# A change to a kernel

A Trainium2 kernel in Tile for eight cores. Each change is traced through the code before it is run; then its result is given, and at the end why.

## The inputs

From the reference program:

~~~python
kernel_name = 'mk_macaron_d1_jaxref_r8_df00b2'
~~~

The reference program's inputs, by name, type and shape, before any split over the cores:

~~~text
L0_attn_x: bfloat16 [4, 512, 128]
L0_attn_Wq: bfloat16 [128, 128]
L0_attn_Wk: bfloat16 [128, 128]
L0_attn_Wv: bfloat16 [128, 128]
L0_ffn_ln1_g: bfloat16 [128]
L0_ffn_ln1_b: bfloat16 [128]
L0_ffn_ln2_g: bfloat16 [128]
L0_ffn_ln2_b: bfloat16 [128]
L0_ffn_wq: bfloat16 [128, 128]
L0_ffn_bq: bfloat16 [128]
L0_ffn_wk: bfloat16 [128, 128]
L0_ffn_bk: bfloat16 [128]
L0_ffn_wv: bfloat16 [128, 128]
L0_ffn_bv: bfloat16 [128]
L0_ffn_wo: bfloat16 [128, 128]
L0_ffn_bo: bfloat16 [128]
L0_ffn_gate_w: bfloat16 [128, 8]
L0_ffn_gate_b: bfloat16 [8]
L0_ffn_w1: bfloat16 [8, 128, 512]
L0_ffn_b1: bfloat16 [8, 512]
L0_ffn_w2: bfloat16 [8, 512, 128]
L0_ffn_b2: bfloat16 [8, 128]
~~~

## The kernel

This version passes the check below.

~~~python
import math
import concourse.bass as bass
from concourse import mybir
from concourse.libnrt import (
    TRN2_NUM_CORES_PER_NODE as NODE,
    PhysicalAddress,
    get_dma_mask_from_physical,
    logical_to_physical_core_id,
)
from concourse.kernels.custom_comms.operand import DstId, remote_transfer
F32 = mybir.dt.float32
F16 = mybir.dt.float16
BF = mybir.dt.bfloat16
I32 = mybir.dt.int32
U32 = mybir.dt.uint32
A = mybir.ActivationFunctionType
O = mybir.AluOpType
X = mybir.AxisListType.X
EPS = 1e-5
SH = 0.25
NEG = -30000.0
C1 = 35.0
RMAX, RMIN = 1e30, 1e-30
TINY = 1e-37
W2 = 8
ISQ8 = 1.0 / math.sqrt(8.0)
ISQ128 = 1.0 / math.sqrt(128.0)
NE = 8
E = mybir.EngineType
def input_shard_spec():
    return {}
def _arms(tc, engines):
    for arm in tc.SwitchCoreId(engines, n=2 * NODE):
        yield arm, arm.logical % 8
def _send(cc, arm, rank, sem, src, dst, n_eng):
    base = arm.logical - arm.logical % 8
    pd = logical_to_physical_core_id(base + rank, arm.node_id_4, trn_type="TRN2")
    m = get_dma_mask_from_physical(arm.pa.phys, pd)
    es = [e for e in range(16) if m >> e & 1][:n_eng]
    assert len(es) == n_eng
    pa = PhysicalAddress.from_phys(pd)
    cc.remote_dma_fused(
        [
            remote_transfer(
                dst_ids=[DstId(rid=pa.rid, pnc=pa.pnc)],
                dma_engine_mask=sum(1 << e for e in es),
                remote_sem=sem.sem,
                src=src,
                dst=dst,
            )
        ]
    )
QC = [0, 2]
PH = [[0, 1], [2, 3]]
class Kern:
    def __init__(self, tc, ins, out, cp, wp, ps_s, ps_m, ps_v):
        self.tc, self.nc, self.ins, self.out = tc, tc.nc, ins, out
        self.cp, self.wp, self.ps_s, self.ps_m, self.ps_v = cp, wp, ps_s, ps_m, ps_v
    def mps(self, shape, dt=F32):
        return self.ps_m.tile(shape, dt, tag="m", name="m")
    def load(self):
        nc, tc, cp, ins = self.nc, self.tc, self.cp, self.ins
        p = lambda n: ins["L0_ffn_" + n]
        w = {n: cp.tile([128, 128], BF, name=n) for n in ("wk", "wq", "wv", "wo", "Wq", "Wk", "Wv")}
        self.w = w
        self.vb = cp.tile([128, 8], BF, name="vb")
        self.gw = cp.tile([128, 8], BF, name="gw")
        self.row = cp.tile([1, 128 + 8], BF, name="row")
        o = 0
        self.b1b = [cp.tile([128, 2048], BF, name=f"b1b{i}") for i in range(2)]
        self.b2n = cp.tile([8, 128], BF, name="b2n")
        self.bor, o = self.row[:, o : o + 128], o + 128
        self.gbr = self.row[:, o : o + 8]
        self.w1 = [cp.tile([128, 4, 512], BF, name=f"w1{i}") for i in range(2)]
        self.w2 = cp.tile([128, 8, 4, 128], BF, name="w2")
        one = lambda ap: ap.rearrange("(o n) -> o n", o=1)
        col = lambda eng, i, n: eng.dma_start(out=self.vb[:, i : i + 1], in_=p(n)[:].rearrange("(p o) -> p o", o=1))
        xd = ins["L0_attn_x"]
        S, G = nc.sync, nc.gpsimd
        col(G, 2, "ln2_g")
        col(G, 3, "ln2_b")
        for arm, r in _arms(tc, [mybir.EngineType.SP]):
            h = r & 1
            for i, b in enumerate((h, 1 - h, 2 + h, 3 - h)):
                S.dma_start(out=self.xb[i][:], in_=xd[r // 2, b * 128 : b * 128 + 128, :])
                if i == 0:
                    col(S, 0, "ln1_g")
                    col(S, 1, "ln1_b")
                    col(S, 4, "bq")
                    S.dma_start(out=w["wk"][:], in_=p("wk")[:, :])
                    S.dma_start(out=w["wq"][:], in_=p("wq")[:, :])
        S.dma_start(out=w["wv"][:], in_=p("wv")[:, :])
        for i in range(2):
            S.dma_start(out=self.w1[i][:], in_=p("w1")[4 * i : 4 * i + 4, :, :].rearrange("e h f -> h e f"))
            S.dma_start(out=self.b1b[i][:], in_=one(p("b1")[4 * i : 4 * i + 4, :].flatten()).to_broadcast([128, 2048]))
        S.dma_start(out=w["wo"][:], in_=p("wo")[:, :])
        col(S, 5, "bv")
        S.dma_start(out=self.bor, in_=one(p("bo")[:]))
        S.dma_start(out=self.gw[:], in_=p("gate_w")[:, :])
        S.dma_start(out=self.gbr, in_=one(p("gate_b")[:]))
        S.dma_start(out=self.w2[:], in_=p("w2")[:, :, :].rearrange("e (p c) h -> p e c h", c=4))
        S.dma_start(out=self.b2n[:], in_=p("b2")[:, :])
        for n in ("Wq", "Wk", "Wv"):
            S.dma_start(out=w[n][:], in_=ins["L0_attn_" + n][:, :])
    def consts(self):
        nc, tc, cp = self.nc, self.tc, self.cp
        G, V = nc.gpsimd, nc.vector
        nc.scalar.preload_act_table_set("natural_log_exp_and_others")
        mk = cp.tile([128, 4, 4], F16, name="mk")
        G.memset(mk[:], 1.0)
        G.affine_select(out=mk[:], in_=mk[:], compare_op=O.is_ge, fill=0.0, base=0, pattern=[[-8, 4], [-32, 4]], channel_multiplier=1)
        G.affine_select(out=mk[:], in_=mk[:], compare_op=O.is_ge, fill=0.0, base=7, pattern=[[8, 4], [32, 4]], channel_multiplier=-1)
        self.ident = cp.tile([128, 128], F16, name="ident")
        G.memset(self.ident[:], 1.0)
        G.affine_select(out=self.ident[:], in_=self.ident[:], compare_op=O.is_equal, fill=0.0, base=0, pattern=[[-1, 128]], channel_multiplier=1)
        self.warm = cp.tile([128, 512], F16, name="warm")
        V.memset(self.warm[:], 0.0)
        self.eps = cp.tile([128, 2], F32, name="epst")
        V.memset(self.eps[:, 0:1], EPS)
        V.memset(self.eps[:, 1:2], EPS * EPS)
        self.mc1 = cp.tile([128, 1], F32, name="mc1")
        V.memset(self.mc1[:], -C1)
        self.mh2 = cp.tile([128, 4], F32, name="mh2")
        V.memset(self.mh2[:], -0.5)
        self.one1 = cp.tile([1, 128], F16, name="one1")
        V.memset(self.one1[:], 1.0)
        self.onesh = cp.tile([1, 128], F16, name="onesh")
        V.memset(self.onesh[:], 1.0 / (128.0 * SH))
        self.R = cp.tile([128, 68], F32, name="R")
        V.memset(self.R[:], 1.0)
        self.vaug = [[cp.tile([128, 8, 2, 9], F16, name=f"vaug{f}{c}") for c in range(4)] for f in range(2)]
        self.vaug2 = [cp.tile([128, 129], F16, name=f"vaug2{c}") for c in range(4)]
        for c in range(4):
            V.memset(self.vaug[0][c][:], 1.0)
        self.vec = cp.tile([128, 6], F32, name="vec")
        self.g1, self.b1, self.g2, self.b2, self.bq, self.bv = (self.vec[:, i : i + 1] for i in range(6))
        self.M = cp.tile([128, 16, 128], F16, name="M")
        self.mk = mk
    def masks(self, gs):
        for g in gs:
            self.nc.vector.tensor_copy(self.M[:, 4 * g : 4 * g + 4, :], self.mk[:, :, g].unsqueeze(2).to_broadcast([128, 4, 128]))
    def consts1(self):
        G = self.nc.gpsimd
        self.nc.vector.tensor_copy(self.vec[:, 0:2], self.vb[:, 0:2])
        G.tensor_copy(self.vec[:, 4:5], self.vb[:, 4:5])
    def consts2(self):
        nc, tc, cp = self.nc, self.tc, self.cp
        G, V = nc.gpsimd, nc.vector
        G.tensor_copy(self.vec[:, 2:4], self.vb[:, 2:4])
        self.identb = cp.tile([128, 128], BF, name="identb")
        G.tensor_copy(self.identb[:], self.ident[:])
        self.iot = cp.tile([128, 8], F32, name="iot")
        G.iota(self.iot[:], pattern=[[1, 8]], base=0, channel_multiplier=0, allow_small_or_imprecise_dtypes=True)
        self.mask0 = cp.tile([128, 2, 2, 128], F16, name="mask0")
        G.memset(self.mask0[:], 0.0)
        for i in range(2):
            G.affine_select(out=self.mask0[:, i, i, :], in_=self.mask0[:, i, i, :], compare_op=O.is_ge, fill=NEG, base=0, pattern=[[1, 128]], channel_multiplier=-1)
        for arm, r in _arms(tc, [mybir.EngineType.Pool]):
            h = r & 1
            G.memset(self.mask0[:, 0, 1, :], NEG if h else 0.0)
            G.memset(self.mask0[:, 1, 0, :], 0.0 if h else NEG)
        for c in range(4):
            G.memset(self.vaug2[c][:], 1.0)
            G.memset(self.vaug[1][c][:], 1.0)
    def fill(self, t, rhs, k):
        for _ in range(k if t else 0):
            self.nc.tensor.matmul(t[:, 0, 0:128], lhsT=self.warm[:, 0:128], rhs=rhs, start=True, stop=True)
    def warm_up(self, k):
        for i in range(k):
            n = 2 if i == k - 1 or not i else 1
            self.nc.tensor.matmul(self.V[:, 0:n, :], lhsT=self.warm[:, 0:128], rhs=self.warm[:, 0 : n * 160], start=True, stop=True, skip_group_check=True)
    def prep_attn2(self):
        nc, cp = self.nc, self.cp
        t = self.mps([128, 2, 128], BF)
        nc.tensor.transpose(t[:, 0, :], self.w["Wq"][:], self.identb[:])
        nc.tensor.transpose(t[:, 1, :], self.w["Wk"][:], self.identb[:])
        wt = cp.tile([128, 2, 128], BF, name="wqkT")
        nc.vector.tensor_copy(wt[:], t[:])
        a = self.mps([128, 128])
        nc.tensor.matmul(a[:], lhsT=wt[:, 0, :], rhs=wt[:, 1, :], start=True, stop=True)
        self.A2 = cp.tile([128, 128], F16, name="A2")
        nc.vector.tensor_scalar(self.A2[:], a[:], ISQ128, None, op0=O.mult)
    def prep_out(self):
        nc, cp = self.nc, self.cp
        b = self.mps([1, 128])
        nc.tensor.matmul(b[:], lhsT=self.vb[:, 5:6], rhs=self.w["wo"][:], start=True, stop=False)
        nc.tensor.matmul(b[:], lhsT=self.one1[:, 0:1], rhs=self.bor, start=False, stop=True)
        self.bo2 = cp.tile([1, 128], F16, name="bo2")
        nc.vector.tensor_copy(self.bo2[:], b[:])
    def prep_moe(self):
        nc, cp = self.nc, self.cp
        d = cp.tile([128, 1], F32, name="dcol")
        nc.gpsimd.tensor_scalar(d[:], self.b2, 1.0 / SH, None, op0=O.mult)
        nc.gpsimd.tensor_tensor(d[:], d[:], self.g2, op=O.subtract)
        nc.gpsimd.tensor_scalar(d[:], d[:], 1.0 / 128.0, None, op0=O.mult)
        D = cp.tile([128, 128], F16, name="Dm")
        nc.gpsimd.tensor_scalar(D[:], self.ident[:], self.g2, d[:], op0=O.mult, op1=O.add)
        self.W1 = [cp.tile([128, 512], F16, name=f"W1s{e}") for e in range(8)]
        self.GW = cp.tile([128, 8], F16, name="GWs")
        for e in range(8):
            c = self.mps([128, 512])
            nc.tensor.matmul(c[:], lhsT=D[:], rhs=self.w1[e // 4][:, e % 4, :], start=True, stop=True)
            nc.vector.scalar_tensor_tensor(self.W1[e][:], self.b1b[e // 4][:, e % 4 * 512 : e % 4 * 512 + 512], 1.0 / (128.0 * SH), c[:], op0=O.mult, op1=O.add)
            yield
        g = self.mps([128, 8])
        nc.tensor.matmul(g[:], lhsT=D[:], rhs=self.gw[:], start=True, stop=False)
        nc.tensor.matmul(g[:], lhsT=self.onesh[:], rhs=self.gbr, start=False, stop=True)
        nc.vector.tensor_copy(self.GW[:], g[:])
        self.prep_attn2()
        self.prep_out()
        yield
    def stats(self, mv, src, n=128):
        nc = self.nc
        st = self.wp.tile([128, 6], F32, tag="st", name="st", bufs=6)
        nc.vector.bn_stats(st[0:n], src)
        nc.vector.bn_aggr(mv, st[0:n])
    def rstd(self, out, var, n=128, k=1, double=False, act=True):
        nc = self.nc
        l = self.wp.tile([128, 4], F32, tag="ln", name="ln", bufs=8)[0:n, 0:k]
        if act:
            bias = self.eps[0:n, 1:2] if double else self.eps[0:n, 0:1]
            nc.scalar.activation(l, var, A.Ln, scale=1.0 + EPS if double else 1.0, bias=bias)
            nc.scalar.activation(out, l, A.Exp, scale=-0.5)
        else:
            if double:
                nc.vector.tensor_scalar(l, var, 1.0 + EPS, EPS * EPS, op0=O.mult, op1=O.add)
            else:
                nc.vector.tensor_scalar(l, var, EPS, None, op0=O.add)
            nc.gpsimd.tensor_tensor(out, l, self.mh2[0:n, 0:k], op=O.pow)
    def new_ffn(self, f, xs, qc, tag=""):
        cp = self.cp
        s = type("S", (), {})()
        s.f, s.xs, s.qc = f, xs, qc
        s.kT = [cp.tile([128, 128], F16, name=f"kT{tag}{f}{c}") for c in range(4)]
        s.Q = [cp.tile([128, 16, 128], F16, name=f"Q{tag}{f}{t}") for t in range(len(qc))]
        s.h0 = [cp.tile([128, 128], F32, name=f"h0{tag}{f}{t}") for t in range(len(qc))]
        s.tag = tag
        s.started = [False] * 2
        s.st, s.sums = {}, {}
        return s
    def front_mv(self, s, cs):
        k = len(cs)
        mv = self.cp.tile([128, k, 2], F32, name=f"mvf{s.tag}{s.f}{cs[0]}")
        r = self.cp.tile([128, k], F32, name=f"rf{s.tag}{s.f}{cs[0]}")
        r0 = self.cp.tile([128, k], F32, name=f"r0f{s.tag}{s.f}{cs[0]}")
        for i, c in enumerate(cs):
            self.stats(mv[:, i, :], s.xs[c])
            s.st[c] = (mv[:, i, 0:1], r[:, i : i + 1], r0[:, i : i + 1])
        s.sums[cs[0]] = mv, r, r0
    def front_rstd(self, s, cs, act):
        k = len(cs)
        mv, r, r0 = s.sums[cs[0]]
        self.rstd(r[:], mv[:, :, 1], k=k, double=True, act=act)
        self.rstd(r0[:], mv[:, :, 1], k=k, act=act)
    def front_stats(self, s, cs, act):
        self.front_mv(s, cs)
        self.front_rstd(s, cs, act)
    def front(self, s, c, act, between=None):
        nc, wp = self.nc, self.wp
        x = s.xs[c]
        mu, r1, r0 = s.st[c]
        xn = wp.tile([128, 128], F16, tag="xnf", name="xnf", bufs=4)
        nc.vector.tensor_scalar(xn[:], x, mu, r1, op0=O.subtract, op1=O.mult)
        tp = self.mps([128, 128], F16)
        nc.tensor.transpose(tp[:], xn[:], self.ident[:])
        if between:
            between()
        hnT = wp.tile([128, 128], F16, tag="hnT", name="hnT", bufs=3)
        if act:
            nc.scalar.activation(hnT[:], tp[:], A.Identity, scale=self.g1, bias=self.b1)
        else:
            nc.vector.tensor_scalar(hnT[:], tp[:], self.g1, self.b1, op0=O.mult, op1=O.add)
        qt = s.qc.index(c) if c in s.qc else None
        n = 128 if qt is not None else 0
        kq = self.mps([128, 2, 128])
        if n:
            nc.tensor.matmul(kq[:, 0, 0:n], lhsT=self.w["wq"][:], rhs=hnT[:, 0:n], start=True, stop=True)
        nc.tensor.matmul(kq[:, 1, :], lhsT=self.w["wk"][:], rhs=hnT[:], start=True, stop=True)
        if between:
            self.warm_up(W2)
        if n:
            qb = wp.tile([128, 128], F16, tag="qb", name="qb")
            nc.vector.tensor_scalar(qb[:], kq[:, 0, 0:n], self.bq, ISQ8, op0=O.add, op1=O.mult)
        def heads(gs):
            for g in gs:
                hs = slice(4 * g, 4 * g + 4)
                eng = nc.vector if qt == 0 or s.tag else nc.gpsimd
                eng.tensor_tensor(s.Q[qt][:, hs, :], qb[:].unsqueeze(1).to_broadcast([128, 4, n]), self.M[:, hs, :], op=O.mult)
        if act:
            nc.scalar.copy(s.kT[c][:], kq[:, 1, :])
        else:
            nc.vector.tensor_copy(s.kT[c][:], kq[:, 1, :])
        if n:
            heads((0, 1))
        v = self.mps([128, 128])
        nc.tensor.matmul(v[:], lhsT=hnT[:], rhs=self.w["wv"][:], start=True, stop=True)
        nc.vector.tensor_copy(self.vaug[s.f][c][:, :, :, 0:8], v[:].rearrange("p (a h d) -> p a h d", h=2, d=8))
        if n:
            heads((2, 3))
        if n:
            nc.gpsimd.tensor_scalar(s.h0[qt][:], x[0:n], mu[0:n], r0[0:n], op0=O.subtract, op1=O.mult)
    def exp_step(self, s, qt, c, gp):
        nc, wp = self.nc, self.wp
        pv = self.pv[qt]
        if not s.started[qt]:
            s.started[qt] = True
            nc.vector.memset(self.V[:, qt, :], TINY)
        S = self.ps_s.tile([128, 2, 512], F32, tag="S", name="S")
        for gg in range(2):
            h = 4 * (2 * gp + gg)
            nc.tensor.matmul(S[:, gg, :], lhsT=s.kT[c][:], rhs=s.Q[qt][:, h : h + 4, :].rearrange("p j q -> p (j q)"), start=True, stop=True)
        P = wp.tile([128, 8, 128], BF, tag="P", name="P", bufs=6)
        nc.scalar.activation(P[:].rearrange("p h q -> p (h q)"), S[:].rearrange("p g q -> p (g q)"), A.Exp, bias=self.mc1[:])
        va = self.vaug[s.f][c][:].rearrange("p a h e -> p a (h e)")
        for i in range(8):
            pr, hp = 4 * gp + i // 2, i % 2
            nc.tensor.matmul(pv[:, pr, 9 * hp : 9 * hp + 9], lhsT=P[:, i, :], rhs=va[:, pr, 8 * hp : 8 * hp + 9], start=False, stop=False, skip_group_check=True)
    def steps(self, s, qt, cs):
        for c in cs:
            for gp in (0, 1):
                self.exp_step(s, qt, c, gp)
                yield
    def tail(self, s, qt, dst, act, on_act, wide=False, hook=None):
        nc, wp = self.nc, self.wp
        pv = self.pv[qt % 2]
        c0 = s.f * 32 + qt % 2 * 16
        rec = self.R[:, c0 : c0 + 16].rearrange("p (a h) -> p a h", h=2)
        nc.vector.reciprocal(rec, pv[:, :, 8:10])
        on = wp.tile([128, 8, 2, 8], F16, tag="on", name="on")
        nc.vector.tensor_tensor(on[:], pv.rearrange("p a (h e) -> p a h e", h=2)[:, :, :, 0:8], rec.unsqueeze(3).to_broadcast([128, 8, 2, 8]), op=O.mult)
        dm = self.ps_s.tile([128, 2, 512], F32, tag="S", name="S") if wide else None
        self.fill(dm, on[:].rearrange("p a h d -> p (a h d)"), 5)
        pr = self.mps([128, 128])
        nc.tensor.matmul(pr[:], lhsT=self.one1[:], rhs=self.bo2[:], start=True, stop=False)
        tp = self.mps([128, 128], F16)
        nc.tensor.transpose(tp[:], on[:].rearrange("p a h d -> p (a h d)"), self.ident[:])
        oT = wp.tile([128, 128], F16, tag="oT", name="oT")
        nc.vector.tensor_copy(oT[:], tp[:])
        nc.tensor.matmul(pr[:], lhsT=oT[:], rhs=self.w["wo"][:], start=False, stop=True)
        self.fill(dm, oT[:], 20)
        xff = wp.tile([128, 128], F32, tag="xff", name="xff")
        nc.vector.tensor_tensor(xff[:], pr[:], s.h0[qt][:], op=O.add)
        if hook:
            hook[0]()
        yield
        mv = wp.tile([128, 2], F32, tag="mv2", name="mv2")
        self.stats(mv[:], xff[:])
        r2 = wp.tile([128, 1], F32, tag="r2", name="r2")
        self.rstd(r2[:], mv[:, 1:2], act=act)
        xn2 = wp.tile([128, 128], F16, tag="xn2", name="xn2")
        nc.vector.tensor_scalar(xn2[:], xff[:], mv[:, 0:1], r2[:], op0=O.subtract, op1=O.mult)
        tp2 = self.mps([128, 128], F16)
        nc.tensor.transpose(tp2[:], xn2[:], self.ident[:])
        self.fill(dm, xn2[:], 4)
        xsT = wp.tile([128, 128], F16, tag="xsT", name="xsT")
        nc.vector.tensor_scalar(xsT[:], tp2[:], SH, None, op0=O.add)
        yield
        if wide:
            base = self.base(s, qt, xff)
            with self.tc.manual_schedule(engines={E.PE, E.DVE, E.Activation, E.Pool}):
                self.moe_wide(base, xsT, dst, hook and hook[1])
            yield
            return
        mids = {}
        def mid(e):
            mids[e] = self.mps([128, 4, 128])
            self.mid(mids[e][:], e, xsT)
        lg = self.gate(xsT)
        mid(0)
        g = self.onehot(lg)
        acc = self.base(s, qt, xff)[:]
        yield
        for e in range(8):
            mr = self.relu(mids[e][:], e in on_act)
            if e < 7:
                mid(e + 1)
            acc = self.combine(e, self.down(e, mr), g, acc, dst)
            if e == 0:
                mhT = self.mhT(g)
            if e == 2:
                acc = self.add_b2(mhT, acc)
            yield
    def mid(self, m, e, xsT):
        for c in range(4):
            self.nc.tensor.matmul(m[:, c, :], lhsT=self.W1[e][:, c::4], rhs=xsT[:], start=True, stop=True)
    def gate(self, xsT):
        lg = self.mps([128, 8])
        self.nc.tensor.matmul(lg[:], lhsT=xsT[:], rhs=self.GW[:], start=True, stop=True)
        return lg
    def onehot(self, lg):
        nc, wp = self.nc, self.wp
        lgs = wp.tile([128, 8], F32, tag="lgs", name="lgs")
        nc.vector.tensor_copy(lgs[:], lg[:])
        mx = wp.tile([128, 8], F32, tag="mx", name="mx")
        nc.vector.max(mx[:], lgs[:])
        ix = wp.tile([128, 8], U32, tag="ix", name="ix")
        nc.vector.max_index(ix[:], mx[:], lgs[:])
        ixf = wp.tile([128, 1], F32, tag="ixf", name="ixf")
        nc.gpsimd.tensor_copy(ixf[:], ix[:, 0:1])
        mh = wp.tile([128, 8], F32, tag="mh", name="mh")
        nc.gpsimd.tensor_scalar(mh[:], self.iot[:], ixf[:], 0.5, op0=O.is_equal, op1=O.mult)
        mh16 = wp.tile([128, 8], F16, tag="mh16", name="mh16")
        nc.gpsimd.tensor_copy(mh16[:], mh[:])
        return mh, mh16
    def base(self, s, qt, xff):
        base = self.wp.tile([128, 128], F32, tag="base", name="base")
        self.nc.vector.scalar_tensor_tensor(base[:], xff[:], 0.5, s.xs[s.qc[qt]], op0=O.mult, op1=O.add)
        return base
    def relu(self, m, on_act):
        mr = self.wp.tile([128, 4, 128], F16, tag="mr", name="mr", bufs=6)
        if on_act:
            self.nc.scalar.activation(mr[:], m, A.Relu)
        else:
            self.nc.vector.tensor_scalar(mr[:], m, 0.0, None, op0=O.max)
        return mr
    def down(self, e, mr):
        y = self.mps([128, 128])
        for c in range(4):
            self.nc.tensor.matmul(y[:], lhsT=mr[:, c, :], rhs=self.w2[:, e, c, :], start=(c == 0), stop=(c == 3))
        return y
    def combine(self, e, y, g, acc, dst):
        nxt = dst if e == 7 else self.wp.tile([128, 128], F32, tag="acc", name="acc", bufs=4)[:]
        self.nc.vector.scalar_tensor_tensor(nxt, y[:], g[0][:, e : e + 1], acc, op0=O.mult, op1=O.add)
        return nxt
    def mhT(self, g):
        mt = self.mps([8, 128], F16)
        self.nc.tensor.transpose(mt[:], g[1][:], self.ident[:])
        mhT = self.wp.tile([8, 128], F16, tag="mhT", name="mhT")
        self.nc.vector.tensor_copy(mhT[:], mt[:])
        return mhT
    def add_b2(self, mhT, acc):
        bs = self.mps([128, 128])
        self.nc.tensor.matmul(bs[:], lhsT=mhT[:], rhs=self.b2n[:], start=True, stop=True)
        a2 = self.wp.tile([128, 128], F32, tag="acc", name="acc", bufs=4)
        self.nc.vector.tensor_tensor(a2[:], bs[:], acc, op=O.add)
        return a2[:]
    def moe_wide(self, base, xsT, dst, hook):
        mids = {}
        def mid2(e):
            m = self.ps_s.tile([128, 2, 4, 128], F32, tag="S", name="S")
            for i in range(2):
                mids[e + i] = m[:, i]
                self.mid(m[:, i], e + i, xsT)
        lg = self.gate(xsT)
        mid2(0)
        mid2(2)
        g = self.onehot(lg)
        if hook:
            hook()
        mr = {}
        r = lambda e, a: mr.update({e: self.relu(mids[e], a)})
        r(0, True)
        r(1, False)
        r(2, True)
        y0 = self.down(0, mr[0])
        mid2(4)
        r(3, False)
        y1 = self.down(1, mr[1])
        acc = self.combine(0, y0, g, base[:], dst)
        r(4, True)
        y2 = self.down(2, mr[2])
        acc = self.combine(1, y1, g, acc, dst)
        mhT = self.mhT(g)
        mid2(6)
        r(5, False)
        y3 = self.down(3, mr[3])
        acc = self.combine(2, y2, g, acc, dst)
        r(6, True)
        y4 = self.down(4, mr[4])
        acc = self.combine(3, y3, g, acc, dst)
        r(7, True)
        y5 = self.down(5, mr[5])
        acc = self.combine(4, y4, g, acc, dst)
        acc = self.add_b2(mhT, acc)
        y6 = self.down(6, mr[6])
        acc = self.combine(5, y5, g, acc, dst)
        y7 = self.down(7, mr[7])
        acc = self.combine(6, y6, g, acc, dst)
        self.combine(7, y7, g, acc, dst)
    def attn2_x(self, c, act):
        nc, wp = self.nc, self.wp
        x = self.x1[c][:]
        mv = wp.tile([128, 2], F32, tag="mvf", name="mvf", bufs=4)
        r = wp.tile([128, 1], F32, tag="r1f", name="r1f", bufs=4)
        self.stats(mv[:], x)
        self.rstd(r[:], mv[:, 1:2], act=act)
        xn = wp.tile([128, 128], F16, tag="xnf", name="xnf", bufs=4)
        nc.vector.tensor_scalar(xn[:], x, mv[:, 0:1], r[:], op0=O.subtract, op1=O.mult)
        tp = self.mps([128, 128], F16)
        nc.tensor.transpose(tp[:], xn[:], self.ident[:])
        nc.vector.tensor_copy(self.xT[c][:], tp[:])
    def attn2(self, ph, act):
        nc, wp = self.nc, self.wp
        x1 = self.x1
        cs = PH[ph]
        for c in cs:
            self.attn2_x(c, act)
            yield
        nq = 128 * len(cs)
        GT = wp.tile([128, 256], F16, tag="GT", name="GT")
        for i, c in enumerate(cs):
            g = self.mps([128, 128])
            nc.tensor.matmul(g[:], lhsT=self.A2[:], rhs=self.xT[c][:], start=True, stop=True)
            nc.vector.tensor_copy(GT[:, i * 128 : i * 128 + 128], g[:])
        ks = list(range(cs[-1] + 1))
        P = wp.tile([128, 4, 256], BF, tag="P2", name="P2")
        Ss = []
        for kp in (cs,) if ph == 0 else (PH[0], cs):
            S = self.mps([128, 2, 256])
            Ss.append((kp, S))
            diag = kp is cs
            if diag:
                nc.tensor.matmul(S[:].rearrange("p a b -> p (a b)"), lhsT=self.ident[:], rhs=self.mask0[:].rearrange("p a b q -> p (a b q)"), start=True, stop=False, skip_group_check=True)
            for i, k in enumerate(kp):
                nc.tensor.matmul(S[:, i, :], lhsT=self.xT[k][:], rhs=GT[:], start=not diag, stop=True, skip_group_check=True)
        for c in cs:
            v = self.mps([128, 128])
            nc.tensor.matmul(v[:], lhsT=self.xT[c][:], rhs=self.w["Wv"][:], start=True, stop=True)
            nc.vector.tensor_copy(self.vaug2[c][:, 0:128], v[:])
        for kp, S in Ss:
            nc.scalar.activation(P[:, kp[0] : kp[0] + 2, :], S[:], A.Exp)
        yield
        for i, c in enumerate(cs):
            o = self.mps([128, 129])
            for k in ks:
                nc.tensor.matmul(o[:], lhsT=P[:, k, i * 128 : i * 128 + 128], rhs=self.vaug2[k][:], start=(k == 0), stop=(k == ks[-1]))
            rec = self.R[:, 64 + c : 65 + c]
            nc.vector.reciprocal(rec, o[:, 128:129])
            nc.vector.scalar_tensor_tensor(self.x2[c][:], o[:, 0:128], rec, x1[c][:], op0=O.mult, op1=O.add)
            yield
    def forward(self):
        nc, tc, cp = self.nc, self.tc, self.cp
        self.x1 = [cp.tile([128, 128], F32, name=f"x1{c}") for c in range(4)]
        self.x2 = [cp.tile([128, 128], F32, name=f"x2{c}") for c in range(4)]
        self.xT = [cp.tile([128, 128], F16, name=f"xT{c}") for c in range(4)]
        res = [cp.tile([128, 128], BF, name=f"res{t}") for t in range(2)]
        allr = [cp.tile([128, 8, 128], BF, name=f"allr{t}") for t in range(2)]
        bad = cp.tile([1, 1], F32, name="bad")
        allf = cp.tile([1, 8], F32, name="allf")
        self.xb = [cp.tile([128, 128], BF, name=f"xb{i}") for i in range(4)]
        x1 = self.x1
        xdst = [x1[1][:], x1[3][:]]
        self.V = self.ps_v.tile([128, 2, 160], F32, name="V")
        self.pv = [self.V[:, i, :].rearrange("p (a e) -> p a e", e=20) for i in range(2)]
        with tc.collective(replica_groups=[list(range(8))], shared_outs=xdst + [a[:] for a in allr] + [allf[:]], sems=5) as cc:
            def send1(qt):
                for arm, r in _arms(tc, [mybir.EngineType.Pool]):
                    _send(cc, arm, r ^ 1, cc.sems[qt], x1[QC[qt]][:], xdst[qt], 16)
            def send_flag():
                hi = cp.tile([128, 68], F32, name="f_hi")
                lo = cp.tile([128, 68], F32, name="f_lo")
                nc.gpsimd.tensor_scalar(hi[:], self.R[:], RMAX, None, op0=O.is_gt)
                nc.gpsimd.tensor_scalar(lo[:], self.R[:], RMIN, None, op0=O.is_lt)
                nc.gpsimd.tensor_tensor(hi[:], hi[:], lo[:], op=O.add)
                nc.vector.tensor_reduce(lo[:, 0:1], hi[:], axis=X, op=O.max)
                nc.gpsimd.tensor_reduce(bad[:], lo[:, 0:1], axis=mybir.AxisListType.XYZWC, op=O.max)
                for arm, r in _arms(tc, [mybir.EngineType.Pool]):
                    _send(cc, arm, 0, cc.sems[4], bad[:], allf[:, r : r + 1], 1)
            flag = cp.tile([1, 1], I32, name="flag")
            self.flag = flag
            def take_flags():
                for arm, r in _arms(tc, [mybir.EngineType.Pool]):
                    if r == 0:
                        cc.wait_inc(cc.sems[4], 8, acquire=[allf[:]])
                        nc.gpsimd.tensor_reduce(flag[:], allf[:], axis=mybir.AxisListType.XYZWC, op=O.max)
                    else:
                        nc.gpsimd.memset(flag[:], 0)
            def send2(qt):
                for arm, r in _arms(tc, [mybir.EngineType.Pool]):
                    _send(cc, arm, 0, cc.sems[2 + qt], res[qt][:], allr[qt][:, r, :], NE)
            xs1 = [t[:] for t in self.xb]
            s1 = self.new_ffn(0, xs1, QC)
            s2 = self.new_ffn(1, [t[:] for t in self.x2], QC)
            def chain1(qt, act, on_act, fact, wide=False):
                while "prep" not in done:
                    yield
                yield from self.tail(s1, qt, x1[QC[qt]][:], act, on_act, wide)
                send1(qt)
                yield
                while qt and f"a{qt - 1}" not in done:
                    yield
                cc.wait_inc(cc.sems[qt], 16, acquire=[xdst[qt]])
                yield from self.attn2(qt, True)
                done.add(f"a{qt}")
                self.front_stats(s2, PH[qt], fact)
                for c in PH[qt]:
                    self.front(s2, c, fact)
                    yield
            def chain2(qt, act, on_act, wide):
                yield from self.tail(s2, qt, res[qt][:], act, on_act, wide, (send_flag, take_flags) if qt else None)
                send2(qt)
                yield
            def chain_prep():
                for c in (2, 3):
                    self.front(s1, c, False)
                    yield
                g = self.prep_moe()
                while next(g, "end") != "end":
                    next(g, "end")
                    yield
            done, live = set(), []
            def start(name, gen):
                live.append((name, gen))
                next(gen)
            def tick():
                for it in list(live):
                    if next(it[1], "end") == "end":
                        live.remove(it)
                        done.add(it[0])
            def exps(s, items):
                for qt, cs, need, after in items:
                    while not all(n in done for n in need):
                        tick()
                    for _ in self.steps(s, qt, cs):
                        tick()
                    for name, g in after:
                        start(name, g())
            def early():
                self.consts1()
                self.masks([2, 3])
                self.warm_up(5)
                self.front_mv(s1, [1, 2, 3])
            with tc.manual_schedule(engines={E.DVE, E.Activation, E.PE, E.Pool, E.SP}):
                self.consts()
                self.load()
                self.warm_up(25)
                self.masks([0])
                self.front_stats(s1, [0], True)
                self.masks([1])
                self.front(s1, 0, True, early)
                self.front_rstd(s1, [1, 2, 3], True)
                self.consts2()
                self.front(s1, 1, False)
            start("prep", chain_prep())
            C = [lambda q=q, a=a: chain1(q, *a) for q, a in enumerate(((False, (1, 3, 5, 7), True), (True, (0, 2, 4, 6), True, True)))]
            D = [lambda q=q, a=a: chain2(q, *a) for q, a in enumerate(((False, (5, 7), False), (True, (0, 2, 4, 6), True)))]
            exps(s1, [(0, [0], [], []), (0, [1, 2, 3], [], [("c0", C[0])]), (1, range(4), [], [("c1", C[1])])])
            exps(s2, [(0, [0, 1], ["c0"], []), (0, [2, 3], ["c1"], [("d0", D[0])]), (1, range(4), [], [("d1", D[1])])])
            while live:
                tick()
            for arm, r in _arms(tc, [mybir.EngineType.Pool, mybir.EngineType.SP]):
                if r == 0:
                    for qt in range(2):
                        n, lo = 128, 256 * qt
                        cc.wait_inc(cc.sems[2 + qt], 8 * NE, acquire=[allr[qt][:]])
                        for h in range(2):
                            nc.sync.dma_start(
                                out=self.out[:, lo + h * n : lo + h * n + n, :].rearrange("b p f -> p b f"),
                                in_=allr[qt][:, h::2, :],
                            )
    def safe_softmax(self, S, nk, m0, P):
        nc, wp = self.nc, self.wp
        m = wp.tile([128, 2], F32, tag="sm", name="sm")
        nc.vector.tensor_reduce(m[:, 0:m0], S, axis=X, op=O.max)
        n = wp.tile([128, 2], F32, tag="sn", name="sn")
        nc.vector.tensor_scalar(n[:, 0:m0], m[:, 0:m0], -1.0, None, op0=O.mult)
        for i in range(m0):
            nc.scalar.activation(P[:, i, :], S[:, i, :], A.Exp, bias=n[:, i : i + 1])
    def safe_T(self, P, nk):
        nc, wp = self.nc, self.wp
        t = self.mps([128, 4, 128], F16)
        for c in range(nk):
            nc.tensor.transpose(t[:, c, :], P[:, c * 128 : c * 128 + 128], self.ident[:])
        T = wp.tile([128, 4, 128], F16, tag="sT", name="sT")
        nc.vector.tensor_copy(T[:, 0:nk, :], t[:, 0:nk, :])
        return T
    def safe_ffn(self, s, dst, after):
        nc, wp = self.nc, self.wp
        self.front_stats(s, [0, 1, 2, 3], True)
        for c in range(4):
            self.front(s, c, False)
        for qt in range(4):
            pv = self.pv[qt % 2]
            nc.vector.memset(self.V[:, qt % 2, :], 0.0)
            for pr in range(8):
                S = self.ps_s.tile([128, 2, 512], F32, tag="S", name="S")
                for hp in range(2):
                    for c in range(4):
                        nc.tensor.matmul(S[:, hp, c * 128 : c * 128 + 128], lhsT=s.Q[qt][:, 2 * pr + hp, :], rhs=s.kT[c][:], start=True, stop=True)
                P = wp.tile([128, 2, 512], F16, tag="sP", name="sP")
                self.safe_softmax(S[:], 512, 2, P)
                for hp in range(2):
                    T = self.safe_T(P[:, hp, :], 4)
                    for c in range(4):
                        va = self.vaug[s.f][c][:].rearrange("p a h e -> p a (h e)")
                        nc.tensor.matmul(pv[:, pr, 9 * hp : 9 * hp + 9], lhsT=T[:, c, :], rhs=va[:, pr, 8 * hp : 8 * hp + 9], start=False, stop=False, skip_group_check=True)
            for _ in self.tail(s, qt, dst(qt), True, ()):
                pass
            after(qt)
    def safe(self):
        nc, tc, cp, wp = self.nc, self.tc, self.cp, self.wp
        rows = [0, 1, 2, 3]
        xd = self.ins["L0_attn_x"]
        v = nc.values_load(self.flag[0:1, 0:1], min_val=0, max_val=2)
        with tc.If(v != 0):
            mask = cp.tile([128, 128], F32, name="smask")
            nc.gpsimd.memset(mask[:], 0.0)
            nc.gpsimd.affine_select(out=mask[:], in_=mask[:], compare_op=O.is_ge, fill=NEG, base=0, pattern=[[-1, 128]], channel_multiplier=1)
            xs = [cp.tile([128, 128], BF, name=f"sx{c}") for c in rows]
            s1 = self.new_ffn(0, [t[:] for t in xs], rows, "s")
            s2 = self.new_ffn(1, [t[:] for t in self.x2], rows, "s")
            with tc.For_i(0, 4, 1) as b:
                for c in rows:
                    nc.sync.dma_start(out=xs[c][:], in_=xd[bass.ds(b, 1), c * 128 : c * 128 + 128, :].rearrange("b p f -> p (b f)"))
                self.safe_ffn(s1, lambda qt: self.x1[qt][:], lambda qt: None)
                for c in rows:
                    self.attn2_x(c, True)
                    t = self.mps([128, 128])
                    nc.tensor.matmul(t[:], lhsT=self.xT[c][:], rhs=self.w["Wv"][:], start=True, stop=True)
                    nc.vector.tensor_copy(self.vaug2[c][:, 0:128], t[:])
                    g = self.mps([128, 128])
                    nc.tensor.matmul(g[:], lhsT=self.A2[:], rhs=self.xT[c][:], start=True, stop=True)
                    GT = wp.tile([128, 128], F16, tag="sG", name="sG")
                    nc.vector.tensor_copy(GT[:], g[:])
                    S = self.ps_s.tile([128, 2, 512], F32, tag="S", name="S")
                    for k in range(c + 1):
                        nc.tensor.matmul(S[:, 0, k * 128 : k * 128 + 128], lhsT=GT[:], rhs=self.xT[k][:], start=True, stop=True)
                    diag = S[:, 0, c * 128 : c * 128 + 128]
                    nc.vector.tensor_tensor(diag, diag, mask[:], op=O.add)
                    nk = 128 * (c + 1)
                    P = wp.tile([128, 2, 512], F16, tag="sP", name="sP")
                    self.safe_softmax(S[:, 0:1, 0:nk], nk, 1, P[:, 0:1, 0:nk])
                    T = self.safe_T(P[:, 0, :], c + 1)
                    o = self.mps([128, 129])
                    for k in range(c + 1):
                        nc.tensor.matmul(o[:], lhsT=T[:, k, :], rhs=self.vaug2[k][:], start=(k == 0), stop=(k == c))
                    rec = wp.tile([128, 1], F32, tag="srec", name="srec")
                    nc.vector.reciprocal(rec[:], o[:, 128:129])
                    nc.vector.scalar_tensor_tensor(self.x2[c][:], o[:, 0:128], rec[:], self.x1[c][:], op0=O.mult, op1=O.add)
                ro = [wp.tile([128, 128], BF, tag="sro", name="sro", bufs=4) for _ in rows]
                self.safe_ffn(
                    s2,
                    lambda qt: ro[qt][:],
                    lambda qt: nc.sync.dma_start(out=self.out[bass.ds(b, 1), qt * 128 : qt * 128 + 128, :].rearrange("b p f -> p (b f)"), in_=ro[qt][:]),
                )
def kernel(tc, ins, outs):
    nc = tc.nc
    PS = bass.MemoryType.PSUM
    with (
        tc.tile_pool(name="cp", bufs=1) as cp,
        tc.tile_pool(name="wp", bufs=2) as wp,
        tc.tile_pool(name="ps_s", bufs=2, space=PS) as ps_s,
        tc.tile_pool(name="ps_m", bufs=3, space=PS) as ps_m,
        tc.tile_pool(name="ps_v", bufs=1, space=PS) as ps_v,
    ):
        k = Kern(tc, ins, outs[0], cp, wp, ps_s, ps_m, ps_v)
        k.forward()
        k.safe()
~~~

## The check

Each version is built for the chip and then run in the instruction-level simulator with its race detector on. The run must end, and the outputs must be finite and agree with the reference within bounds. A version can fail by a data race, a semaphore race, a deadlock, NaN or inf, wrong values, a read of memory that it has not written, or a refusal by the build. The simulator fills memory that was never written with NaN and refuses most reads of bytes that still belong to an earlier tile. Tile gives a tile its slot at its first write; tiles of one tag take their slots in the order in which the code first writes them, while other ready work may be reordered; a deadlock over slots is found when the kernel is built. The race detector takes semaphore waits and drains, with what follows from them, as order. Queue order serves between TensorE's matmuls and transposes, except in the row-tile case below; on another engine it does not order a compute instruction's write after an earlier compute instruction's read, whatever the distance. It also counts as data races, when nothing orders them, two engines on one PSUM bank and 32-partition quadrant, reads included; two matmuls from different row tiles of one tiling mode into one bank and quadrant; and two Pool instructions in which different Q7 cores both read or both write the same 16 partitions, the cores being counted from each operand's start partition. A wait on an engine's compute instruction covers its earlier compute instructions. Most reads of SBUF or PSUM bytes last written under another tensor's name are refused, padding included.

## Change 1, to the kernel above

~~~diff
--- before.py
+++ after.py
@@ -450,28 +450,28 @@
         mr = {}
         r = lambda e, a: mr.update({e: self.relu(mids[e], a)})
         r(0, True)
-        r(1, False)
-        r(2, True)
+        r(2, False)
         y0 = self.down(0, mr[0])
-        mid2(4)
+        r(1, True)
         r(3, False)
         y1 = self.down(1, mr[1])
+        mid2(4)
+        y2 = self.down(2, mr[2])
+        mhT = self.mhT(g)
         acc = self.combine(0, y0, g, base[:], dst)
+        acc = self.combine(1, y1, g, acc, dst)
+        mid2(6)
         r(4, True)
-        y2 = self.down(2, mr[2])
-        acc = self.combine(1, y1, g, acc, dst)
-        mhT = self.mhT(g)
-        mid2(6)
-        r(5, False)
         y3 = self.down(3, mr[3])
         acc = self.combine(2, y2, g, acc, dst)
-        r(6, True)
+        r(5, True)
         y4 = self.down(4, mr[4])
         acc = self.combine(3, y3, g, acc, dst)
-        r(7, True)
+        acc = self.add_b2(mhT, acc)
+        r(6, True)
         y5 = self.down(5, mr[5])
         acc = self.combine(4, y4, g, acc, dst)
-        acc = self.add_b2(mhT, acc)
+        r(7, True)
         y6 = self.down(6, mr[6])
         acc = self.combine(5, y5, g, acc, dst)
         y7 = self.down(7, mr[7])
~~~

### Trace

1. The diff is one hunk, all inside `moe_wide`.
   - Relu part: the order 0, 1, 2, 3 becomes 0, 2, 1, 3. Relu 1 moves to ScalarE and relu 2 to VectorE. It touches the banks of two "S" tiles and tag "mr" (6 slots).
   - `mid2(4)` moves behind `down(1)`. It touches tag "S" (2 slots).
   - `down(2)` and `mhT(g)` move ahead of `combine(0)`, and `combine(1)` and `mid2(6)` follow. They touch tag "m" of `ps_m` (3 slots).
   - Relu 5 goes to ScalarE, `add_b2` moves behind `combine(3)`, and relus 6 and 7 shift later. They touch tags "mr", "m" and "acc" (4 slots).

2. Relu engines. `mid2(0)` fills tile A with experts 0 and 1, one bank each, since [4,128] fp32 is 2 KiB. `mid2(2)` fills tile B the same way. ScalarE now reads both banks of A and VectorE both banks of B, so the two engines never share a bank here. Both `relu` forms are already used by other experts on the same operand types, PSUM fp32 in and SBUF F16 out, and both engines may read PSUM. Legal.

3. Does `mid2(4)` find an "S" slot? The tile for experts 4 and 5 takes A's slot. A's readers are `r(0, True)` and `r(1, True)`, both issued earlier on ScalarE and waiting only on finished PE work. `mid2(6)` takes B's slot. B's readers `r(2, False)` and `r(3, False)` stand earlier on VectorE. On this tag no reader sits behind the write that needs it gone, so the tag closes on those four relus.

4. Tag "mr". The first writes run 0, 2, 1, 3, 4, 5, 6, 7. The seventh (expert 6) reuses mr0, read by `down(0)`. The eighth (expert 7) reuses the second slot, mr2, read by `down(2)`. Both are issued on PE earlier than the reusing relu. The dictionary `mr` is keyed by expert, so `down(1, mr[1])` still gets its own data and the order swap does no harm.

5. Tag "m", counted by hand. `ps_m` has `bufs=3`, and `mps` always passes `tag="m"`. The first writes inside `moe_wide` are lg, y0, y1, y2, mt and then y3.
   - lg is released by `nc.vector.tensor_copy(lgs[:], lg[:])` in `onehot`, early on VectorE.
   - y0, y1 and y2 are written by PE through `down(0)`, `down(1)` and `down(2)`. The only reader of each is its own `combine`.
   - At `mhT = self.mhT(g)`, no `combine` has been issued yet. All three slots hold y0, y1 and y2.
   - `mt = self.mps([8, 128], F16)` is the fourth live tile. Its first write is `nc.tensor.transpose(mt[:], g[1][:], self.ident[:])`. It needs the slot of y0, which is free only after `acc = self.combine(0, y0, g, base[:], dst)`.

   Can `combine(0)` run in time?

6. Order on VectorE. `mhT` contains `self.nc.vector.tensor_copy(mhT[:], mt[:])`, and the new text puts this copy before `combine(0, ...)`. The call is made under `with self.tc.manual_schedule(engines={E.PE, E.DVE, E.Activation, E.Pool})`, so PE and VectorE both keep the written order. The Trainium skill states that the VectorE queue is strict FIFO, so a blocked copy holds back what stands behind it. The ring is as follows:
   - the transpose into mt on PE waits for the slot of y0;
   - that slot waits for `combine(0)` on VectorE;
   - `combine(0)` stands behind the copy of mt;
   - the copy waits for the transpose.

   Nothing outside can break it. No other generator is interleaved inside `moe_wide`, and any "m" tile still live from outside would only make slots scarcer.

7. Does the old text avoid this by its count? There `combine(0)` and `combine(1)` both precede `mhT`, so only y2 and mt are live there. The same three slots suffice, which agrees with `bufs=3`. The failure therefore comes from the moved lines alone.

8. The rest. `add_b2` behind `combine(3)` allocates bs after y4 and before y5; y3 has been combined by then and y4 has no later obstacle but its own slot. bs has a reader on VectorE ahead of `combine(4)`, and at that point only y4 and bs are live. That closes. The "acc" chain passes each tile to the next operation, with one value alive beside the new one, under 4 slots. The sum only moves b2's addend earlier, so no value is lost. Each expert is still combined once.

9. Weighing. The slot ring in steps 5 and 6 is met in the first wide tail, `chain1` with `qt` 1, and again in `chain2` with `qt` 1. It holds on every timing, because both engines have a fixed order there. A cycle over slots is found when the kernel is built. No race or wrong value was found to come ahead of it. The forecast is a deadlock over the three "m" slots at `mhT(g)`.

Verdict before the run: it deadlocks (chance of passing: 3 in 100).

### Result

The version deadlocked.

~~~text
concourse.bass_interp.DeadlockException: Deadlock detected!
Tile m_3758 (needed by I-3759, InstMatmult from kernel.py::427) is waiting for a slot of tag 'm' (without tag= or offset=, a tile's tag is its name) of pool 'ps_m' (bufs=3); all of that tag's slots are held by m_3730, m_3739, m_3753.
If the tiles on a line above must be live at the same time, raise bufs= for their tag or give some of them another tag.
Core 0, ins I-3761, InstTensorCopy from kernel.py::429 deadlocked waiting for instruction I-3759, InstMatmult from kernel.py::427 to complete in instruction I-3761
Core 0, ins I-3763, InstTensorScalarPtr from kernel.py::423 deadlocked waiting for instruction I-3761, InstTensorCopy from kernel.py::429 to start in instruction I-3763
Core 0, ins I-3765, InstTensorScalarPtr from kernel.py::423 deadlocked waiting for instruction I-3763, InstTensorScalarPtr from kernel.py::423 to complete in instruction I-3765
Core 0, ins I-3767, InstMatmult from kernel.py::385 deadlocked waiting for instruction I-3759, InstMatmult from kernel.py::427 to start in instruction I-3767
Core 0, ins I-3768, InstMatmult from kernel.py::385 deadlocked waiting for instruction I-3767, InstMatmult from kernel.py::385 to start in instruction I-3768
Core 0, ins I-3769, InstMatmult from kernel.py::385 deadlocked waiting for instruction I-3768, InstMatmult from kernel.py::385 to start in instruction I-3769
Core 0, ins I-3770, InstMatmult from kernel.py::385 deadlocked waiting for instruction I-376
~~~

## Why change 1 failed

Another version passed the same check. Against the failing version:

~~~diff
--- before.py
+++ after.py
@@ -457,9 +457,9 @@
         y1 = self.down(1, mr[1])
         mid2(4)
         y2 = self.down(2, mr[2])
-        mhT = self.mhT(g)
         acc = self.combine(0, y0, g, base[:], dst)
         acc = self.combine(1, y1, g, acc, dst)
+        mhT = self.mhT(g)
         mid2(6)
         r(4, True)
         y3 = self.down(3, mr[3])
~~~

Every `mps` tile shares tag "m" of `ps_m`, built with `bufs=3`. The change writes `y2 = self.down(2, mr[2])` and then `mhT = self.mhT(g)` before any `combine`. The tiles y0, y1 and y2 then fill the three slots, each freed only by its own `combine`. These are likely the message's m_3730, m_3739 and m_3753, and m_3758 is likely `mt`, the fourth tile.

The first write of `mt` is the transpose in `mhT`, likely I-3759, which waits for a slot. I-3761, likely the copy out of `mt`, waits for it to complete. I-3763, likely `combine(0)`, waits for that copy to start, because the call runs under `manual_schedule` with `E.DVE` and keeps the written order. The only operation that would free a slot first stands behind the copy, so the ring closes. I-3767, likely a matmul of `mid2(6)`, merely waits behind the transpose.

The deciding rule comes from the code (three slots, fixed order) and the message, which names the held slots.

The repair moves `mhT = self.mhT(g)` behind both `combine` lines. y0 and y1 are then freed without needing `mt`, leaving y2 and `mt` on three slots. This removes the cycle and so cures it.

On a chip. The build stops while the instructions are being ordered, so no program exists and nothing reaches a chip.

The trace in hindsight. The forecast was right. Step 5 decided it by counting y0, y1 and y2 in three slots before `mhT`, and step 6 closed the ring through the VectorE copy standing before `combine(0)`. The message repeats that order from I-3759 to I-3761 to I-3763. 

Step 4's "reuses mr0" and "reuses the second slot, mr2" rest on a guess about which freed slot is handed out, and the failing run stops before it shows this. The passing version keeps the relu swap, the later `mid2(4)` and the moved `add_b2`, so the doubts of steps 2, 3, 4 and 8 are settled for the check. Its live count at `mhT`, y2 and `mt`, equals the one step 7 found in the old text.

To carry over. When a tile-allocating helper with its own VectorE copy is moved ahead of readers on that engine in a manual schedule, count the tag's live tiles at its first write. If all slots are held, check whether every reader that would free one stands behind that copy.
